# A change to a kernel

A Trainium2 kernel in Tile for eight cores. Each change is traced through the code before it is run; then its result is given, and at the end why.

## The inputs

From the reference program:

~~~python
kernel_name = 'mk_xattn_ffn_d1_seqx_r4_87dd29'
~~~

The reference program's inputs, by name, type and shape, before any split over the cores:

~~~text
x: bfloat16 [4, 512, 512]
ctx_1024: bfloat16 [4, 512, 256]
L0_xattn_in_proj_w: bfloat16 [512, 256]
L0_xattn_conv_w: bfloat16 [512, 4]
L0_xattn_conv_b: bfloat16 [512]
L0_xattn_x_proj_w: bfloat16 [48, 512]
L0_xattn_dt_proj_w: bfloat16 [512, 16]
L0_xattn_dt_proj_b: bfloat16 [512]
L0_xattn_A_log: bfloat16 [512, 16]
L0_xattn_D: bfloat16 [512]
L0_ffn_w_gate: bfloat16 [2048, 512]
L0_ffn_w_up: bfloat16 [2048, 512]
L0_ffn_w_down: bfloat16 [512, 2048]
L0_ffn_ln_weight: bfloat16 [2048]
~~~

## The kernel

This version passes the check below.

~~~python
from concourse import bass, mybir
BF = mybir.dt.bfloat16
F16 = mybir.dt.float16
F32 = mybir.dt.float32
ACT = mybir.ActivationFunctionType
OP = mybir.AluOpType
AX = mybir.AxisListType
RND = 1536.0
FLOOR = 1e-5 * 1e-5 ** 0.5
GROUP = [list(range(8))]
CH = [(0, 256), (256, 128), (384, 128)]
def input_shard_spec():
    full = ("core_a", "core_b", "hbm")
    return {
        "ctx_1024": (("core_b", "hbm"), None, None),
        "L0_xattn_dt_proj_w": ("core_a", None),
        "L0_xattn_dt_proj_b": ("core_a",),
        "L0_xattn_A_log": ("core_a", None),
        "L0_xattn_D": ("core_a",),
        "L0_ffn_w_gate": (full, None),
        "L0_ffn_w_up": (full, None),
        "L0_ffn_w_down": (None, full),
    }
def kernel(tc, ins, outs):
    nc = tc.nc
    out = outs[0]
    x, ctx = ins["x"], ins["ctx_1024"]
    wi_d, cw_d, cb_d = ins["L0_xattn_in_proj_w"], ins["L0_xattn_conv_w"], ins["L0_xattn_conv_b"]
    xpw_d = ins["L0_xattn_x_proj_w"]
    dtw_d, dtb_d = ins["L0_xattn_dt_proj_w"], ins["L0_xattn_dt_proj_b"]
    al_d, D_d = ins["L0_xattn_A_log"], ins["L0_xattn_D"]
    wg_d, wu_d, wd_d, lnw_d = (ins["L0_ffn_w_gate"], ins["L0_ffn_w_up"],
                               ins["L0_ffn_w_down"], ins["L0_ffn_ln_weight"])
    V, S, G, T, SP = nc.vector, nc.scalar, nc.gpsimd, nc.tensor, nc.sync
    with tc.sbuf_pool(name="sb", bufs=1) as sb, \
         tc.sbuf_pool(name="wk", bufs=2) as wk, \
         tc.sbuf_pool(name="stp", bufs=3) as stp, \
         tc.psum_pool(name="pd", bufs=2) as pd, \
         tc.psum_pool(name="py", bufs=1) as py, \
         tc.psum_pool(name="ps", bufs=3) as ps, \
         tc.manual_schedule():
        def psum(shape, dtype=F32):
            return ps.tile(shape, dtype, name="ps_t", tag="ps_t")
        def psum2(shape):
            return pd.tile(shape, F32, name="dB", tag="dB")
        def const(shape, dtype, name, tag=None):
            return sb.tile(shape, dtype, name=name, tag=tag or name)
        wsg = const([128, 8, 3], F32, "wsg")
        wallA = const([128, 8, 2048], BF, "wallA")
        wallB = const([128, 8, 1024], BF, "wallB")
        yzr = [const([128, 2, 8, Lc // 8], BF, f"yzr{i}") for i, (_, Lc) in enumerate(CH)]
        gat = [const([128, 4096 if Lc == 256 else 2048], BF, f"gat{i}") for i, (_, Lc) in enumerate(CH)]
        collective = tc.collective(replica_groups=GROUP, sems=9,
                                   shared_outs=[wsg[:], wallA[:], wallB[:]] + [t[:] for t in yzr + gat])
        cc = collective.__enter__()
        sems = iter(cc.sems)
        def exchange(dst, src, **pattern):
            sem = next(sems)
            inc = cc.remote_dma_broadcast_einops(dst, src, remote_sem=sem, **pattern)
            cc.wait_inc(sem, inc, acquire=[dst])
        warm = const([128, 512], BF, "warm", "t_warm")
        V.memset(warm[:], 0.0)
        ctxn = const([128, 4, 256], BF, "ctxn", "t_h1")
        cr = ctx[0, :, :].rearrange("(c p) d -> p c d", p=128)
        S.dma_start(out=ctxn[:, 0:2, :], in_=cr[:, 0:2, :])
        pid = SP.partition_id()
        own = SP.snap((pid // 4) * 256)
        oth = SP.snap(256 - (pid // 4) * 256)
        zro = SP.snap((pid % 4) * 512 + (pid // 4) * 256)
        wi = const([128, 4, 256], BF, "wi", "t_hl1")
        cw = const([128, 4, 4], BF, "cw")
        cb = const([128, 4], BF, "cb")
        xpw = const([48, 512], BF, "xpw")
        wraw = const([128, 3, 1024], BF, "wraw", "t_x1")
        halves = ((0, own), (1, oth))
        def load(eng, dst, src, off):
            eng.dma_start(out=dst, in_=src[bass.ds(off, 256), :].rearrange("(c p) d -> p c d", p=128))
        for hh, off in halves:
            load(SP, wi[:, 2 * hh:2 * hh + 2, :], wi_d, off)
            load(SP, cw[:, 2 * hh:2 * hh + 2, :], cw_d, off)
        S.dma_start(out=ctxn[:, 2:4, :], in_=cr[:, 2:4, :])
        for hh, off in halves:
            SP.dma_start(out=cb[:, 2 * hh:2 * hh + 2],
                         in_=cb_d[bass.ds(off, 256)].rearrange("(c p) -> p c", p=128))
        zx = const([128, 2, 512], BF, "zx", "t_lnf")
        xflat = x[:, :, :].rearrange("b s d -> (b s) d")
        SP.dma_start(out=zx[:], in_=xflat[bass.ds(zro, 256), :].rearrange("(c p) d -> p c d", p=128))
        for hh, off in halves:
            SP.dma_start(out=xpw[:, 256 * hh:256 * hh + 256], in_=xpw_d[:, bass.ds(off, 256)])
        for m, (w_d, c) in enumerate(((wg_d, 2), (wu_d, 2), (wd_d, 4))):
            SP.dma_start(out=wraw[:, m, :].rearrange("p (c d) -> p c d", c=c),
                         in_=w_d[:, :].rearrange("(c p) d -> p c d", p=128))
        dtw = const([128, 2, 16], BF, "dtw")
        al = const([128, 2, 16], BF, "al")
        Dv = const([128, 2], BF, "Dv")
        dtT = const([33, 2, 128], BF, "dtT")
        V.memset(dtT[:], 0.0)
        ones = const([128, 128], BF, "ones")
        onesf = const([128, 128], F32, "onesf")
        idb = const([128, 128], BF, "idb")
        nid = const([128, 128], BF, "nid")
        idh = const([128, 128], F16, "idh")
        swp = const([128, 128], F32, "swp")
        G.memset(ones[:], 1.0)
        def diag(dst, src, base=0):
            G.affine_select(out=dst, in_=src, pattern=[[-1, 128]], compare_op=OP.is_equal,
                            fill=0.0, base=base, channel_multiplier=1)
        diag(idb[:], ones[:])
        G.dma_start(out=dtw[:], in_=dtw_d[:, :].rearrange("(c p) r -> p c r", p=128))
        G.dma_start(out=dtT[32:33, :, :], in_=dtb_d[:].rearrange("(o c p) -> o c p", o=1, c=2))
        dcw = const([128, 16, 128], BF, "dcw", "t_h0")
        cwf = cw[:].rearrange("p a b -> p (a b)")
        for hh in range(2):
            G.affine_select(out=dcw[:, 8 * hh:8 * hh + 8, :],
                            in_=cwf[:, 8 * hh:8 * hh + 8].unsqueeze(2).broadcast_to([128, 8, 128]),
                            pattern=[[0, 8], [-1, 128]], compare_op=OP.is_equal,
                            fill=0.0, base=0, channel_multiplier=1)
        G.dma_start(out=al[:], in_=al_d[:, :].rearrange("(c p) r -> p c r", p=128))
        G.dma_start(out=Dv[:], in_=D_d[:].rearrange("(c p) -> p c", p=128))
        xd = const([33, 512], BF, "xd")
        G.memset(xd[32:33, :], 1.0)
        G.memset(onesf[:], 1.0)
        mhalf = const([128, 4], F32, "mhalf")
        G.memset(mhalf[:], -0.5)
        phalf = const([128, 1], F32, "phalf")
        G.memset(phalf[:], 0.5)
        idf = const([128, 128], F32, "idf")
        diag(idf[:], onesf[:])
        G.affine_select(out=swp[:, 0:64], in_=onesf[:, 0:64], pattern=[[-1, 64]], compare_op=OP.is_equal,
                        fill=0.0, base=-64, channel_multiplier=1)
        G.affine_select(out=swp[:, 64:128], in_=onesf[:, 0:64], pattern=[[-1, 64]], compare_op=OP.is_equal,
                        fill=0.0, base=0, channel_multiplier=1)
        dD = const([128, 2, 128], BF, "dD")
        G.affine_select(out=dD[:], in_=Dv[:].unsqueeze(2).broadcast_to([128, 2, 128]),
                        pattern=[[0, 2], [-1, 128]], compare_op=OP.is_equal,
                        fill=0.0, base=0, channel_multiplier=1)
        G.tensor_copy(idh[:], idb[:])
        G.tensor_scalar(nid[:], idb[:], -1.0, None, OP.mult)
        pair = const([128, 128], F32, "pair")
        G.tensor_copy(pair[:], idb[:])
        G.tensor_tensor(out=pair[:], in0=pair[:], in1=swp[:], op=OP.add)
        dA0 = [const([128, 4, 256], BF, f"dAr{i}") for i in range(3)]
        dA1 = const([128, 2, 2, 16, 128], BF, "dA1")
        for t in dA0:
            V.memset(t[:, :, 0:1], 0.0)
        for c in range(2):
            V.memset(dA1[:, c, :, :, 0:1], 0.0)
        def filler(ap, n):
            for _ in range(n):
                T.matmul(ap, lhsT=warm[:, 0:128], rhs=warm[:, 0:ap.shape[-1]], start=True, stop=True,
                         skip_group_check=True)
        S.preload_act_table_set("silu_and_others")
        ctxT = const([128, 2, 512], BF, "ctxT", "t_hq1")
        wiT = const([128, 2, 512], BF, "wiT", "t_hqT1")
        pw = psum([128, 512])
        filler(pw[:], 7)
        def transpose_pair(dst, src, base, evac):
            pt = psum([128, 2, 2, 128], BF)
            for dc in range(2):
                for k in range(2):
                    T.transpose(pt[:, dc, k, :], src[:, base + k, dc * 128:dc * 128 + 128], idb[:])
            evac(dst[:, :, base * 128:base * 128 + 256], pt[:].rearrange("p a b c -> p a (b c)"))
        cbf = const([128, 4], F32, "cbf")
        xs = const([128, 4, 516], BF, "xs", "t_hqT0")
        V.memset(xs[:, :, 0:4], 0.0)
        u = const([128, 4, 512], BF, "u")
        def in_proj(c0, et, fill=0):
            p1 = psum([128, 256])
            filler(p1[:], fill)
            for dc in range(2):
                T.matmul(p1[:], lhsT=wiT[:, dc, et * 128:et * 128 + 128],
                         rhs=ctxT[:, dc, c0:c0 + 256], start=dc == 0, stop=dc == 1)
            V.tensor_copy(xs[:, et, 4 + c0:260 + c0], p1[:])
        nconv = [0]
        def conv(c0, et, fill=0):
            nconv[0] += 1
            if nconv[0] % 3:
                p2 = psum2([128, 1, 256])[:, 0, :]
            else:
                p2 = py.tile([128, 2, 256], F32, name="ypt")[:, 0, :]
            filler(p2, fill)
            for j in range(4):
                T.matmul(p2, lhsT=dcw[:, et * 4 + j, :],
                         rhs=xs[:, et, 1 + j + c0:257 + j + c0], start=j == 0, stop=j == 3)
            S.activation(out=u[:, et, c0:c0 + 256], in_=p2, func=ACT.Silu, bias=cbf[:, et:et + 1])
        zst = const([128, 2, 6], F32, "zst")
        zmv = const([128, 2, 2], F32, "zmv")
        zrs = const([128, 2], F32, "zrs")
        zve = const([128, 2], F32, "zve")
        znb = const([128, 2], F32, "znb")
        sz = const([128, 2, 512], BF, "sz")
        def z_silu(et):
            S.activation(out=sz[:, et, :], in_=zx[:, et, :], func=ACT.Silu, scale=zrs[:, et:et + 1],
                         bias=znb[:, et:et + 1])
        transpose_pair(ctxT, ctxn, 0, V.tensor_copy)
        transpose_pair(wiT, wi, 0, S.copy)
        in_proj(0, 0, 3)
        in_proj(0, 1)
        transpose_pair(wiT, wi, 2, S.copy)
        transpose_pair(ctxT, ctxn, 2, V.tensor_copy)
        V.tensor_copy(cbf[:], cb[:])
        conv(0, 0)
        in_proj(0, 2)
        conv(0, 1)
        in_proj(0, 3)
        in_proj(256, 0)
        conv(0, 2)
        in_proj(256, 1)
        conv(0, 3)
        in_proj(256, 2)
        xpT = const([128, 4, 48], BF, "xpT")
        pt = psum([128, 4, 48], BF)
        for et in range(4):
            T.transpose(pt[:, et, :], xpw[:, et * 128:et * 128 + 128], idb[:48, :48])
        V.tensor_copy(xpT[:, :, 0:16], pt[:, :, 0:16])
        V.tensor_copy(xpT[:, :, 16:32], pt[:, :, 32:48])
        V.tensor_copy(xpT[:, :, 32:48], pt[:, :, 16:32])
        conv(256, 0)
        in_proj(256, 3)
        for et in range(2):
            V.bn_stats(out=zst[:, et, :], in_=zx[:, et, :])
        conv(256, 1)
        pt = psum([16, 2, 128], BF)
        for et in range(2):
            T.transpose(pt[:, et, :], dtw[:, et, :], idb[:])
        V.tensor_copy(dtT[0:16, :, :], pt[:])
        for et in range(2):
            V.bn_aggr(out=zmv[:, et, :], in_=zst[:, et, :])
        BTq = const([128, 4, 16, 4], BF, "BTq")
        dgB = [const([128, 2, 16, 128], BF, f"dgB{i}", f"t_dgB{i}") for i in range(2)]
        Cd = nc.dram_tensor("Cd", [16, 512], BF)
        Cb = const([128, 16, 512], BF, "Cb")
        delta = const([128, 2, 512], BF, "delta")
        du = const([128, 2, 512], BF, "du")
        duT = const([128, 4, 256], BF, "duT")
        def x_proj(c0):
            p1 = psum([32, 256])
            for et in range(4):
                T.matmul(p1[:], lhsT=xpT[:, et, 0:32], rhs=u[:, et, c0:c0 + 256], start=et == 0, stop=et == 3)
            V.tensor_copy(xd[0:32, c0:c0 + 256], p1[:])
            SP.dma_start(out=Cd[:, c0:c0 + 256], in_=xd[16:32, c0:c0 + 256])
            for g in range(4 if c0 == 0 else 2):
                n = 4 if c0 == 0 else 8
                SP.dma_start(out=Cb[:, g * n:g * n + n, c0:c0 + 256],
                             in_=Cd[g * n:g * n + n, c0:c0 + 256].unsqueeze(0).broadcast_to([128, n, 256]))
        def b_proj(c0):
            p2 = psum([128, 2, 16])
            for k in range(2):
                lc = c0 // 128 + k
                for et in range(4):
                    T.matmul(p2[:, k, :], lhsT=u[:, et, lc * 128:lc * 128 + 128], rhs=xpT[:, et, 32:48],
                             start=et == 0, stop=et == 3)
            lc = c0 // 128
            V.tensor_copy(BTq[:, lc:lc + 2, :, :], p2[:].unsqueeze(3).broadcast_to([128, 2, 16, 4]))
        def diag_B_vector(lc):
            V.tensor_tensor(out=dgB[lc // 2][:, lc % 2, :, :].rearrange("p n (a b) -> p n a b", b=4),
                            in0=idb[:].rearrange("p (a b) -> p a b", b=4).unsqueeze(1).broadcast_to([128, 16, 32, 4]),
                            in1=BTq[:, lc, :, :].unsqueeze(2).broadcast_to([128, 16, 32, 4]), op=OP.mult)
        def diag_B_pool(lc):
            G.affine_select(out=dgB[lc // 2][:, lc % 2, :, :], in_=BTq[:, lc, :, 0:1].broadcast_to([128, 16, 128]),
                            pattern=[[0, 16], [-1, 128]], compare_op=OP.is_equal,
                            fill=0.0, base=0, channel_multiplier=1)
        def dt_matmul(c0, et):
            p3 = psum([128, 256])
            T.matmul(p3[:], lhsT=dtT[:, et, :], rhs=xd[:, c0:c0 + 256], start=True, stop=True)
            return p3
        sm = [const([128, 256], F32, f"sm{i}") for i in range(2)]
        def softplus(c0, et, p3):
            S.activation(out=sm[et][:], in_=p3[:], func=ACT.Exp)
            S.activation(out=sm[et][:], in_=sm[et][:], func=ACT.Ln, bias=1.0)
            V.scalar_tensor_tensor(out=delta[:, et, c0:c0 + 256], in0=sm[et][:], scalar=80.0,
                                   in1=p3[:], op0=OP.min, op1=OP.max)
            V.tensor_tensor(out=du[:, et, c0:c0 + 256], in0=delta[:, et, c0:c0 + 256],
                            in1=u[:, et, c0:c0 + 256], op=OP.mult)
        def du_transpose(c0, et, evac):
            lc = c0 // 128
            p4 = psum([128, 2, 128], BF)
            for k in range(2):
                T.transpose(p4[:, k, :], du[:, et, (lc + k) * 128:(lc + k) * 128 + 128], idb[:])
            evac(duT[:, lc:lc + 2, et * 128:et * 128 + 128], p4[:])
        wst = const([128, 3], F32, "wst")
        def w_abs(m):
            V.tensor_reduce(out=wst[:, m:m + 1], in_=wraw[:, m, :], axis=AX.X, op=OP.add, apply_absolute_value=True)
        x_proj(0)
        V.tensor_scalar(zve[:], zmv[:, :, 1], 1e-5, None, OP.add)
        G.tensor_tensor(out=zrs[:], in0=zve[:], in1=mhalf[:, 0:2], op=OP.pow)
        conv(256, 2)
        b_proj(0)
        diag_B_pool(1)
        p3 = dt_matmul(0, 0)
        conv(256, 3)
        for et in range(2):
            V.scalar_tensor_tensor(out=znb[:, et:et + 1], in0=zmv[:, et, 0:1], scalar=-1.0, in1=zrs[:, et:et + 1],
                                   op0=OP.mult, op1=OP.mult)
        diag_B_vector(0)
        z_silu(0)
        z_silu(1)
        S.preload_act_table_set("natural_log_exp_and_others")
        Aneg = const([128, 2, 16], F32, "Aneg")
        b_proj(256)
        diag_B_pool(2)
        S.activation(out=Aneg[:], in_=al[:], func=ACT.Exp)
        w_abs(0)
        V.tensor_scalar(Aneg[:], Aneg[:], -1.0, None, OP.mult)
        softplus(0, 0, p3)
        du_transpose(0, 0, V.tensor_copy)
        p3 = dt_matmul(0, 1)
        diag_B_pool(3)
        xr = []
        for ci, (c0, Lc) in enumerate(CH):
            nr = Lc // 8
            t = const([128, 512], BF, f"xr{ci}", "t_warm" if ci == 3 else None)
            if nr < 32:
                G.memset(t[:], 0.0)
            for b in range(4):
                SP.dma_start(out=t[b * nr:b * nr + nr, :],
                             in_=x[b, c0:c0 + Lc, :].rearrange("(l r) d -> l r d", r=8)[:, bass.ds(pid, 1), :])
            xr.append(t)
        lnf = const([128, 1024], BF, "lnf", "t_lnf")
        for h in range(2):
            SP.dma_start(out=lnf[h * 64:h * 64 + 64, :],
                         in_=lnw_d[h * 1024:h * 1024 + 1024].partition_broadcast(64))
        wmean = const([128, 3], F32, "wmean")
        wth = const([128, 2, 3], F32, "wth")
        wpos = const([128, 3, 1024], BF, "wpos", "t_hl0")
        wneg = const([128, 3, 1024], BF, "wneg", "t_hq0")
        wsA = const([128, 2, 1024], BF, "wsA", "t_hh2")
        wsB = const([128, 1024], BF, "wsB", "t_hq2")
        def w_stats():
            p1 = psum([128, 24])
            T.matmul(p1[:], lhsT=onesf[:], rhs=wsg[:].rearrange("p r f -> p (r f)"), start=True, stop=True)
            V.tensor_reduce(out=wmean[:], in_=p1[:].rearrange("p (r f) -> p f r", f=3), axis=AX.X, op=OP.add)
            V.tensor_scalar(wmean[:], wmean[:], 1.0 / 1048576.0, 1e-5, OP.mult, OP.max)
            V.tensor_scalar(wth[:, 0, :], wmean[:], 0.5, None, OP.mult)
            V.tensor_scalar(wth[:, 1, :], wmean[:], -0.5, None, OP.mult)
        def w_tern(m):
            V.tensor_scalar(wpos[:, m, :], wraw[:, m, :], wth[:, 0, m:m + 1], None, OP.is_gt)
            V.tensor_scalar(wneg[:, m, :], wraw[:, m, :], wth[:, 1, m:m + 1], None, OP.is_lt)
        def w_send(m, half):
            pw = psum([128, 4, 128])
            for q in range(4):
                if m < 2:
                    c = (q % 2) * 512 + (half * 2 + q // 2) * 128
                else:
                    c = q * 256 + half * 128
                T.matmul(pw[:, q, :], lhsT=wpos[:, m, c:c + 128], rhs=idb[:], start=True, stop=False)
                T.matmul(pw[:, q, :], lhsT=wneg[:, m, c:c + 128], rhs=nid[:], start=False, stop=True)
            dst = wsA[:, m, half * 512:half * 512 + 512] if m < 2 else wsB[:, half * 512:half * 512 + 512]
            S.copy(dst, pw[:].rearrange("p a b -> p (a b)"))
        def w_gather(m):
            if m == 1:
                exchange(wallA[:], wsA[:].rearrange("p a b -> p (a b)"), repeat="R p f -> S p R f")
            else:
                exchange(wallB[:], wsB[:], repeat="R p f -> S p R f")
        dAc = const([128, 2, 2, 16], F32, "dAc")
        carry = const([128, 2, 2, 16], BF, "carry")
        last = const([128, 2, 2, 16], BF, "last")
        steps = [(0, et, g, 4) for et in range(2) for g in range(4)]
        steps += [(c, et, g, 8) for c in (1, 2) for et in range(2) for g in range(2)]
        dB, st, pr, ypt = {}, {}, {}, {}
        yz = [const([128, 8, 2, Lc // 8], BF, f"yz{i}") for i, (_, Lc) in enumerate(CH)]
        def make_dB(i, fill=1):
            c, et, g, n = steps[i]
            c0, Lc = CH[c]
            t = dB[i] = psum2([128, n, Lc])
            hn = n // 2
            filler(t[:, 0:hn, :].rearrange("p a b -> p (a b)"), fill)
            for k in range(2):
                n0 = g * n + k * hn
                bank = t[:, k * hn:k * hn + hn, :]
                if c > 0:
                    T.matmul(bank[:, :, 0], lhsT=idb[:], rhs=carry[:, c - 1, et, n0:n0 + hn], start=True, stop=False,
                             skip_group_check=True)
                nl = Lc // 128
                for l in range(nl):
                    L = c0 // 128 + l
                    T.matmul(bank[:, :, l * 128:l * 128 + 128], lhsT=duT[:, L, et * 128:et * 128 + 128],
                             rhs=dgB[L // 2][:, L % 2, n0:n0 + hn, :], start=c == 0 and l == 0, stop=l == nl - 1,
                             skip_group_check=True)
        def make_dA0(i):
            c, et, g, n = steps[i]
            a = dA0[i % 3]
            for k in range(n):
                S.activation(out=a[:, k, 1:256], in_=delta[:, et, 1:256], func=ACT.Exp,
                             scale=Aneg[:, et, g * n + k:g * n + k + 1])
        def make_dA1(et, n0, n1):
            for k in range(n0, n1):
                S.activation(out=dA1[:, :, et, k, 1:128],
                             in_=delta[:, et, 256:512].rearrange("p (c l) -> p c l", c=2)[:, :, 1:128],
                             func=ACT.Exp, scale=Aneg[:, et, k:k + 1])
        def make_dAc():
            for c in range(2):
                l = 256 + 128 * c
                V.tensor_tensor(out=dAc[:, c, :, :], in0=Aneg[:],
                                in1=delta[:, :, l:l + 1].broadcast_to([128, 2, 16]), op=OP.mult)
            S.activation(out=dAc[:], in_=dAc[:], func=ACT.Exp)
        def scan(i):
            c, et, g, n = steps[i]
            Lc = CH[c][1]
            a = dA0[i % 3][:] if c == 0 else dA1[:, c - 1, et, g * n:g * n + n, :]
            s = st[i] = stp.tile([128, n, Lc], BF, name="st")
            V.tensor_tensor_scan(out=s[:].rearrange("p a b -> p (a b)"),
                                 data0=a.rearrange("p a b -> p (a b)"),
                                 data1=dB[i][:].rearrange("p a b -> p (a b)"),
                                 initial=0.0, op0=OP.mult, op1=OP.add)
        def keep_last(i):
            c, et, g, n = steps[i]
            if c < 2:
                V.tensor_copy(last[:, c, et, g * n:g * n + n], st[i][:, :, CH[c][1] - 1])
        def make_carry(c, et):
            V.tensor_tensor(out=carry[:, c, et, :], in0=last[:, c, et, :], in1=dAc[:, c, et, :], op=OP.mult)
        def times_C(i, eng):
            c, et, g, n = steps[i]
            c0, Lc = CH[c]
            p = pr[i] = wk.tile([128, n, Lc], BF, name="pr")
            eng.tensor_tensor(out=p[:], in0=st[i][:], in1=Cb[:, g * n:g * n + n, c0:c0 + Lc], op=OP.mult)
        def reduce_n(i):
            c, et, g, n = steps[i]
            c0, Lc = CH[c]
            if g == 0 and et == 0:
                ypt[c] = py.tile([128, 2, 256], F32, name="ypt")
            y = ypt[c][:, et, 0:Lc]
            if g == 0:
                T.matmul(y, lhsT=dD[:, et, :], rhs=u[:, et, c0:c0 + Lc], start=True, stop=False)
            last = (g + 1) * n == 16
            for k in range(n):
                T.matmul(y, lhsT=idb[:], rhs=pr[i][:, k, :], start=False, stop=last and k == n - 1)
        def gate(c, et):
            c0, Lc = CH[c]
            V.tensor_tensor(out=yz[c][:, :, et, :], in0=ypt[c][:, et, 0:Lc].rearrange("p (l s) -> p s l", s=8),
                            in1=sz[:, et, c0:c0 + Lc].rearrange("p (l s) -> p s l", s=8), op=OP.mult)
        def send_y(c):
            exchange(yzr[c][:], yz[c][:], rearrange="R p S t l -> S p t R l")
        class Ffn:
            def __init__(self, c):
                self.c, self.nr = c, CH[c][1] // 8
                self.fold = self.nr == 16
                self.W = 1024 if self.fold else 2048
                f = str(c)
                self.s = const([128, 32], F32, "fs" + f)
                self.t = const([128, 12], F32, "ft" + f)
                if c == 0:
                    self.h = const([128, 2048], BF, "h0", "t_h0")
                    self.hl = const([128, 3072], BF, "hl0", "t_hl0")
                    self.hq = const([128, 3072], F16, "hq0", "t_hq0")
                    self.hqT = const([128, 16, 129], BF, "hqT0", "t_hqT0")
                elif c == 1:
                    self.h = const([128, 1024], BF, "h1", "t_h1")
                    self.hl = const([128, 1024], BF, "hl1", "t_hl1")
                    self.hq = const([128, 1024], F16, "hq1", "t_hq1")
                    self.hqT = const([128, 8, 128], BF, "hqT1", "t_hqT1")
                else:
                    hh = const([128, 2, 1024], BF, "hh2", "t_hh2")
                    self.h, self.hl = hh[:, 0, :], hh[:, 1, :]
                    self.hq = const([128, 1024], F16, "hq2", "t_hq2")
                    self.hqT = const([128, 8, 128], BF, "hqT2", "u")
                self.x1 = x1s[:, c, :]
                self.ln = lnf if self.fold else lnw
            def k(self, a, b=None):
                return self.s[:, a:a + 1 if b is None else b]
            def x_rows(self, two):
                c, nr = self.c, self.nr
                if two:
                    t = psum2([128, 2, 512])
                    self.px = [t[:, 0, :], t[:, 1, :]]
                else:
                    self.px = [psum([128, 512])[:]]
                M = 4 * nr
                for p in self.px:
                    for d in range(2 if self.fold else 1):
                        o = p[d * M:d * M + M, :]
                        T.matmul(o, lhsT=idb[:, :M], rhs=xr[c][:], start=True, stop=False, skip_group_check=True)
                        for h in range(2):
                            for t in range(2):
                                e0 = (h * 2 + t) * 128
                                T.matmul(o[:, e0:e0 + 128],
                                         lhsT=yzr[c][:, t, 4 * h:4 * h + 4, :].rearrange("p b l -> p (b l)"),
                                         rhs=idb[:], start=False, stop=h == 1 and t == 1, skip_group_check=True)
                S.activation(out=self.x1, in_=self.px[-1], func=ACT.Identity, accum_out=self.t[:, 0:1])
            def x_max(self):
                k = self.k
                V.tensor_reduce(out=k(1), in_=self.px[0], axis=AX.X, op=OP.max)
                V.tensor_reduce(out=k(2), in_=self.px[0], axis=AX.X, op=OP.min)
            def x_quant(self, quant):
                k, x1 = self.k, self.x1
                V.tensor_scalar(k(3), self.t[:, 0:1], -1.0 / 512.0, None, OP.mult)
                V.scalar_tensor_tensor(out=k(5), in0=k(2), scalar=-1.0, in1=k(3), op0=OP.mult, op1=OP.subtract)
                V.scalar_tensor_tensor(out=k(6), in0=k(1), scalar=k(3), in1=k(5), op0=OP.add, op1=OP.max)
                V.tensor_scalar(k(7), k(6), FLOOR, 1.0 / 127.0, OP.max, OP.mult)
                V.reciprocal(k(8), k(7))
                V.tensor_scalar(k(9), k(3), k(8), RND, OP.mult, OP.add)
                self.xq = wk.tile([128, 512], F16, name="xq")
                if quant is V:
                    V.tensor_scalar(self.xq[:], x1, k(8), k(9), OP.mult, OP.add)
                else:
                    S.activation(out=self.xq[:], in_=x1, func=ACT.Identity, scale=k(8), bias=k(9))
                sq = const([128, 512], BF, "sq", "xpw")
                S.activation(out=sq[:], in_=x1, func=ACT.Square, bias=k(3), accum_out=self.t[:, 1:2])
            def x_trans(self, evac):
                pt = psum([128, 4, 128], F16)
                for q in range(4):
                    T.transpose(pt[:, q, :], self.xq[:, q * 128:q * 128 + 128], idh[:])
                self.xqT = wk.tile([128, 4, 128], BF, name="xqT")
                if evac is V:
                    V.tensor_scalar(self.xqT[:], pt[:], -RND, None, OP.add)
                else:
                    S.activation(out=self.xqT[:], in_=pt[:], func=ACT.Copy, bias=-RND)
            def x_scale(self):
                k = self.k
                V.tensor_scalar(k(11), self.t[:, 1:2], 1.0 / 512.0, 1e-5, OP.mult, OP.add)
                G.tensor_tensor(out=k(12), in0=k(11), in1=mhalf[:, 0:1], op=OP.pow)
            def x_scale2(self):
                k = self.k
                V.tensor_scalar(k(13, 15), wmean[:, 0:2], k(7), k(12), OP.mult, OP.mult)
                V.tensor_scalar(k(15), k(14), k(14), 1e6, OP.mult, OP.mult)
                V.reciprocal(k(16), k(15))
            def gate_up(self, j, both, tile):
                for m in both:
                    o = tile[m]
                    for q in range(4):
                        sl = slice(m * 1024 + q * 256, m * 1024 + q * 256 + 256)
                        if self.fold:
                            for d in range(2):
                                r = d * 4 + 2 * j
                                T.matmul(o[d * 64:d * 64 + 64, :], lhsT=self.xqT[:, q, d * 64:d * 64 + 64],
                                         rhs=wallA[:, r:r + 2, sl], start=q == 0, stop=q == 3)
                        else:
                            T.matmul(o, lhsT=self.xqT[:, q, :], rhs=wallA[:, 2 * j:2 * j + 2, sl],
                                     start=q == 0, stop=q == 3)
            def glu_act(self, j, tile, evac):
                sl = slice(j * 512, j * 512 + 512)
                S.activation(out=self.hl[:, sl], in_=tile[0], func=ACT.Silu, scale=self.k(13))
                if evac:
                    S.copy(self.h[:, sl], tile[1])
                self.up = self.h[:, sl] if evac else tile[1]
            def glu_mul(self, j, mul, up):
                sl = slice(j * 512, j * 512 + 512)
                V.tensor_tensor(out=self.h[:, sl], in0=up, in1=self.hl[:, sl], op=OP.mult)
                sq = const([128, 512], BF, "sq", "xpw")
                S.activation(out=sq[:], in_=self.h[:, sl], func=ACT.Square, accum_out=self.t[:, 4 + j:5 + j])
                mul.tensor_tensor(out=self.hl[:, sl], in0=self.h[:, sl], in1=self.ln[:, sl], op=OP.mult)
            def glu_max(self, j):
                k = self.k
                sl = slice(j * 512, j * 512 + 512)
                V.tensor_reduce(out=k(17), in_=self.hl[:, sl], axis=AX.X, op=OP.max, apply_absolute_value=True)
                if j == 0:
                    V.tensor_scalar(k(21), k(17), 1.0 / 127.0, None, OP.mult)
                else:
                    V.scalar_tensor_tensor(out=k(21 + j), in0=k(17), scalar=1.0 / 127.0, in1=k(20 + j),
                                           op0=OP.mult, op1=OP.max)
            def h_stats(self):
                k = self.k
                nj = self.W // 512
                pt = psum([128, 2])
                for j in range(nj):
                    T.matmul(pt[:, 0:1], lhsT=pair[:] if self.fold else idf[:], rhs=self.t[:, 4 + j:5 + j],
                             start=j == 0, stop=j == nj - 1)
                V.tensor_scalar(k(27), pt[:, 0:1], 1.0 / 2048.0, k(16), OP.mult, OP.add)
                G.tensor_tensor(out=self.t[:, 8:9], in0=k(27), in1=phalf[:, 0:1], op=OP.pow)
                G.tensor_tensor(out=self.t[:, 9:10], in0=k(27), in1=mhalf[:, 0:1], op=OP.pow)
            def h_quant(self):
                k = self.k
                nj = self.W // 512
                m = k(20 + nj)
                if self.fold:
                    pt = psum([128, 2])
                    T.matmul(pt[:, 0:1], lhsT=swp[:], rhs=m, start=True, stop=True)
                    V.tensor_tensor(out=k(25), in0=m, in1=pt[:, 0:1], op=OP.max)
                    m = k(25)
                V.scalar_tensor_tensor(out=k(26), in0=self.t[:, 8:9], scalar=1e-5 / 127.0, in1=m,
                                       op0=OP.mult, op1=OP.max)
                V.reciprocal(k(28), k(26))
                n = self.W // 2
                for p in range(2):
                    V.tensor_scalar(self.hq[:, p * n:p * n + n], self.hl[:, p * n:p * n + n], k(28), RND, OP.mult, OP.add)
                V.tensor_scalar(k(30), k(26), wmean[:, 2:3], self.t[:, 9:10], OP.mult, OP.mult)
            def h_trans(self, q4, evac):
                pt = psum([128, 4, 128], F16)
                for q in range(4):
                    c = (q4 * 4 + q) * 128
                    T.transpose(pt[:, q, :], self.hq[:, c:c + 128], idh[:])
                o = self.hqT[:, q4 * 4:q4 * 4 + 4, 0:128]
                if evac is V:
                    V.tensor_scalar(o, pt[:], -RND, None, OP.add)
                else:
                    S.activation(out=o, in_=pt[:], func=ACT.Copy, bias=-RND)
            def down(self):
                if self.fold:
                    po = self.po = psum([128, 256])
                    for q in range(16):
                        d, kk = (q % 2), q // 2
                        r = d * 8 + kk
                        for ch in range(2):
                            T.matmul(po[ch * 64:ch * 64 + 64, :], lhsT=self.hqT[:, kk, d * 64:d * 64 + 64],
                                     rhs=wallB[:, r // 2, (r % 2) * 512 + ch * 256:(r % 2) * 512 + ch * 256 + 256],
                                     start=q == 0, stop=q == 15)
                else:
                    po = self.po = psum([128, 512])
                    for r in range(16):
                        T.matmul(po[:], lhsT=self.hqT[:, r, 0:128],
                                 rhs=wallB[:, r // 2, (r % 2) * 512:(r % 2) * 512 + 512],
                                 start=r == 0, stop=r == 15)
            def finish(self):
                k, c, nr = self.k, self.c, self.nr
                c0, Lc = CH[c]
                if self.fold:
                    ot = wk.tile([128, 256], BF, name="ot")
                    for d in range(2):
                        sl = slice(d * 64, d * 64 + 64)
                        V.scalar_tensor_tensor(out=ot[sl, :], in0=self.po[sl, :], scalar=self.s[sl, 30:31],
                                               in1=self.x1[sl, d * 256:d * 256 + 256], op0=OP.mult, op1=OP.add)
                else:
                    ot = wk.tile([128, 512], BF, name="ot")
                    V.scalar_tensor_tensor(out=ot[:], in0=self.po[:], scalar=k(30), in1=self.x1,
                                           op0=OP.mult, op1=OP.add)
                exchange(gat[c][:].rearrange("p (r f) -> p r f", r=8), ot[:], repeat="R p f -> S p R f")
                for d in range(2 if self.fold else 1):
                    cs = slice(d * 256, d * 256 + 256) if self.fold else slice(0, 512)
                    for b in range(4):
                        p0 = d * 64 + b * nr
                        (S if c == 2 and d == 0 else SP).dma_start(
                            out=out[b, c0:c0 + Lc, cs].rearrange("(l r) d -> l r d", r=8),
                            in_=gat[c][p0:p0 + nr, :].rearrange("l (r f) -> l r f", r=8))
        F = [None] * 3
        x1s = None
        def body(i, pool=True, fill=1):
            if i + 1 < len(steps) and i + 1 not in dB:
                make_dB(i + 1, fill)
            scan(i)
            if i > 0:
                keep_last(i - 1)
            times_C(i, G if pool else V)
            if i > 0:
                reduce_n(i - 1)
        make_dA0(0)
        make_dB(0)
        softplus(0, 1, p3)
        make_dA0(1)
        x_proj(256)
        du_transpose(0, 1, V.tensor_copy)
        body(0, fill=2)
        w_abs(1)
        p3 = dt_matmul(256, 0)
        p4 = dt_matmul(256, 1)
        make_dA0(2)
        softplus(256, 0, p3)
        softplus(256, 1, p4)
        body(1, fill=2)
        w_abs(2)
        exchange(wsg[:], wst[:], repeat="R p f -> S p R f")
        du_transpose(256, 0, V.tensor_copy)
        du_transpose(256, 1, V.tensor_copy)
        make_dAc()
        make_dA0(3)
        body(2, fill=2)
        make_dA0(4)
        w_stats()
        w_tern(0)
        w_send(0, 0)
        w_send(0, 1)
        body(3, fill=2)
        make_dA0(5)
        w_tern(1)
        w_send(1, 0)
        w_send(1, 1)
        body(4)
        make_dA0(6)
        w_gather(1)
        body(5)
        make_carry(0, 0)
        make_dA0(7)
        w_tern(2)
        w_send(2, 0)
        w_send(2, 1)
        body(6)
        gate(0, 0)
        make_dA1(0, 0, 8)
        body(7, pool=False)
        make_dA1(0, 8, 16)
        lnw = const([128, 4096], BF, "lnw", "t_dgB0")
        body(8)
        gate(0, 1)
        send_y(0)
        w_gather(2)
        make_carry(0, 1)
        make_dA1(1, 0, 8)
        x1s = const([128, 3, 512], F32, "x1s", "t_x1")
        F[0] = Ffn(0)
        body(9)
        SP.dma_start(out=lnw[:, 0:2048], in_=lnw_d[:].partition_broadcast(128))
        F[0].x_rows(False)
        make_dA1(1, 8, 16)
        F[0].x_max()
        body(10)
        make_carry(1, 0)
        F[0].x_quant(S)
        S.preload_act_table_set("silu_and_others")
        F[0].x_scale()
        body(11, fill=0)
        gate(1, 0)
        F[0].x_trans(S)
        def gu(f, j, evac, pool=False):
            if pool:
                t = psum2([128, 2, 512])
                t0 = [t[:, 0, :], t[:, 1, :]]
            else:
                t0 = [psum([128, 512])[:] for _ in range(2)]
            F[f].gate_up(j, (0, 1), t0)
            F[f].glu_act(j, t0, evac)
            return F[f].up
        F[0].x_scale2()
        up0 = gu(0, 0, True)
        body(12, fill=0)
        make_carry(1, 1)
        F[0].glu_mul(0, V, up0)
        up1 = gu(0, 1, True)
        gate(1, 1)
        send_y(1)
        F[1] = Ffn(1)
        body(13, fill=0)
        F[0].glu_mul(1, V, up1)
        up2 = gu(0, 2, True)
        F[0].glu_max(0)
        F[1].x_rows(False)
        body(14, fill=0)
        F[0].glu_mul(2, V, up2)
        F[1].x_max()
        gate(2, 0)
        F[1].x_quant(S)
        up3 = gu(0, 3, True)
        F[1].x_scale()
        body(15, pool=False)
        reduce_n(15)
        F[0].glu_mul(3, G, up3)
        F[1].x_trans(S)
        F[1].x_scale2()
        F[0].glu_max(1)
        gate(2, 1)
        send_y(2)
        F[2] = Ffn(2)
        up0 = gu(1, 0, False, True)
        F[0].glu_max(2)
        F[1].glu_mul(0, G, up0)
        F[0].glu_max(3)
        up1 = gu(1, 1, False, True)
        F[2].x_rows(False)
        F[2].x_max()
        F[0].h_stats()
        F[2].x_quant(V)
        F[1].glu_mul(1, G, up1)
        F[0].h_quant()
        F[2].x_trans(V)
        F[2].x_scale()
        F[0].h_trans(0, S)
        F[0].h_trans(1, S)
        F[2].x_scale2()
        up0 = gu(2, 0, False, True)
        F[0].h_trans(2, S)
        F[0].h_trans(3, V)
        F[1].glu_max(0)
        F[1].glu_max(1)
        up1 = gu(2, 1, False, True)
        F[2].glu_mul(0, V, up0)
        F[0].down()
        F[2].glu_max(0)
        F[1].h_stats()
        F[2].glu_mul(1, V, up1)
        F[1].h_quant()
        F[2].glu_max(1)
        F[2].h_stats()
        F[2].h_quant()
        F[0].finish()
        for q in range(2):
            F[1].h_trans(q, S if q % 2 else V)
        F[1].down()
        for q in range(2):
            F[2].h_trans(q, S if q % 2 else V)
        F[2].down()
        F[1].finish()
        F[2].finish()
        collective.__exit__(None, None, None)
~~~

## The check

Each version is built for the chip and then run in the instruction-level simulator with its race detector on. The run must end, and the outputs must be finite and agree with the reference within bounds. A version can fail by a data race, a semaphore race, a deadlock, NaN or inf, wrong values, a read of memory that it has not written, or a refusal by the build. The simulator fills memory that was never written with NaN and refuses most reads of bytes that still belong to an earlier tile. Tile gives a tile its slot at its first write; tiles of one tag take their slots in the order in which the code first writes them, while other ready work may be reordered; a deadlock over slots is found when the kernel is built.

## Change 1, to the kernel above

~~~diff
--- before.py
+++ after.py
@@ -558,7 +558,7 @@
                 V.tensor_scalar(k(27), pt[:, 0:1], 1.0 / 2048.0, k(16), OP.mult, OP.add)
                 G.tensor_tensor(out=self.t[:, 8:9], in0=k(27), in1=phalf[:, 0:1], op=OP.pow)
                 G.tensor_tensor(out=self.t[:, 9:10], in0=k(27), in1=mhalf[:, 0:1], op=OP.pow)
-            def h_quant(self):
+            def h_scale(self):
                 k = self.k
                 nj = self.W // 512
                 m = k(20 + nj)
@@ -570,6 +570,8 @@
                 V.scalar_tensor_tensor(out=k(26), in0=self.t[:, 8:9], scalar=1e-5 / 127.0, in1=m,
                                        op0=OP.mult, op1=OP.max)
                 V.reciprocal(k(28), k(26))
+            def h_quant(self):
+                k = self.k
                 n = self.W // 2
                 for p in range(2):
                     V.tensor_scalar(self.hq[:, p * n:p * n + n], self.hl[:, p * n:p * n + n], k(28), RND, OP.mult, OP.add)
@@ -645,15 +647,15 @@
         make_dA0(2)
         softplus(256, 0, p3)
         softplus(256, 1, p4)
+        make_dA0(3)
         body(1, fill=2)
         w_abs(2)
         exchange(wsg[:], wst[:], repeat="R p f -> S p R f")
         du_transpose(256, 0, V.tensor_copy)
         du_transpose(256, 1, V.tensor_copy)
-        make_dAc()
-        make_dA0(3)
         body(2, fill=2)
         make_dA0(4)
+        make_dAc()
         w_stats()
         w_tern(0)
         w_send(0, 0)
@@ -684,21 +686,18 @@
         w_gather(2)
         make_carry(0, 1)
         make_dA1(1, 0, 8)
+        make_dA1(1, 8, 16)
+        S.preload_act_table_set("silu_and_others")
         x1s = const([128, 3, 512], F32, "x1s", "t_x1")
         F[0] = Ffn(0)
         body(9)
         SP.dma_start(out=lnw[:, 0:2048], in_=lnw_d[:].partition_broadcast(128))
         F[0].x_rows(False)
-        make_dA1(1, 8, 16)
+        body(10, fill=2)
+        make_carry(1, 0)
         F[0].x_max()
-        body(10)
-        make_carry(1, 0)
-        F[0].x_quant(S)
-        S.preload_act_table_set("silu_and_others")
+        F[0].x_quant(V)
         F[0].x_scale()
-        body(11, fill=0)
-        gate(1, 0)
-        F[0].x_trans(S)
         def gu(f, j, evac, pool=False):
             if pool:
                 t = psum2([128, 2, 512])
@@ -708,74 +707,78 @@
             F[f].gate_up(j, (0, 1), t0)
             F[f].glu_act(j, t0, evac)
             return F[f].up
+        body(11)
+        F[0].x_trans(S)
+        gate(1, 0)
         F[0].x_scale2()
         up0 = gu(0, 0, True)
         body(12, fill=0)
         make_carry(1, 1)
-        F[0].glu_mul(0, V, up0)
-        up1 = gu(0, 1, True)
         gate(1, 1)
         send_y(1)
+        up1 = gu(0, 1, True)
+        F[0].glu_mul(0, V, up0)
         F[1] = Ffn(1)
         body(13, fill=0)
+        up2 = gu(0, 2, True)
         F[0].glu_mul(1, V, up1)
-        up2 = gu(0, 2, True)
         F[0].glu_max(0)
         F[1].x_rows(False)
+        up3 = gu(0, 3, True)
         body(14, fill=0)
+        F[1].x_max()
         F[0].glu_mul(2, V, up2)
-        F[1].x_max()
+        F[1].x_quant(V)
         gate(2, 0)
-        F[1].x_quant(S)
-        up3 = gu(0, 3, True)
         F[1].x_scale()
+        F[0].glu_mul(3, V, up3)
+        F[0].glu_max(1)
+        F[1].x_trans(S)
+        F[0].glu_max(2)
+        up0 = gu(1, 0, True)
+        F[0].glu_max(3)
         body(15, pool=False)
+        F[1].x_scale2()
+        F[0].h_stats()
         reduce_n(15)
-        F[0].glu_mul(3, G, up3)
-        F[1].x_trans(S)
-        F[1].x_scale2()
-        F[0].glu_max(1)
+        F[0].h_scale()
+        F[0].h_quant()
         gate(2, 1)
         send_y(2)
         F[2] = Ffn(2)
-        up0 = gu(1, 0, False, True)
-        F[0].glu_max(2)
-        F[1].glu_mul(0, G, up0)
-        F[0].glu_max(3)
-        up1 = gu(1, 1, False, True)
+        up1 = gu(1, 1, True)
+        for q in range(4):
+            F[0].h_trans(q, S if q % 2 else V)
+        F[1].glu_mul(0, V, up0)
         F[2].x_rows(False)
+        F[1].glu_max(0)
+        F[0].down()
+        F[1].glu_mul(1, V, up1)
         F[2].x_max()
-        F[0].h_stats()
         F[2].x_quant(V)
-        F[1].glu_mul(1, G, up1)
-        F[0].h_quant()
-        F[2].x_trans(V)
         F[2].x_scale()
-        F[0].h_trans(0, S)
-        F[0].h_trans(1, S)
+        F[2].x_trans(S)
+        F[1].glu_max(1)
         F[2].x_scale2()
         up0 = gu(2, 0, False, True)
-        F[0].h_trans(2, S)
-        F[0].h_trans(3, V)
-        F[1].glu_max(0)
-        F[1].glu_max(1)
+        F[1].h_stats()
+        F[1].h_scale()
+        F[1].h_quant()
+        F[0].finish()
         up1 = gu(2, 1, False, True)
+        for q in range(2):
+            F[1].h_trans(q, S if q % 2 else V)
         F[2].glu_mul(0, V, up0)
-        F[0].down()
+        F[1].down()
         F[2].glu_max(0)
-        F[1].h_stats()
         F[2].glu_mul(1, V, up1)
-        F[1].h_quant()
         F[2].glu_max(1)
         F[2].h_stats()
+        F[1].finish()
+        F[2].h_scale()
         F[2].h_quant()
-        F[0].finish()
-        for q in range(2):
-            F[1].h_trans(q, S if q % 2 else V)
-        F[1].down()
         for q in range(2):
             F[2].h_trans(q, S if q % 2 else V)
         F[2].down()
-        F[1].finish()
         F[2].finish()
         collective.__exit__(None, None, None)
~~~

### Trace

1. The hunks in order.
 - `h_quant` is split. The part up to `V.reciprocal(k(28), k(26))` becomes `h_scale`; the rest keeps the name and rebinds `k`.
 - `make_dA0(3)` moves before `body(1)` (buffer `dA0[0]`), and `make_dAc()` moves after `body(2)` (`dAc`, reading `delta`).
 - `make_dA1(1, 8, 16)` and the silu preload move before `body(9)`. `body(10)` gets `fill=2`, and `F[0].x_max` and `x_quant` follow it, now on V.
 - `body(11)` gets `fill=1` (pd banks). `F[0].x_trans` and `gate(1, 0)` come after it.
 - From `body(12)` to the end, the `gu`, `glu_mul`, `x_*`, `h_*`, `down` and `finish` calls are reordered. `gu(1, …)` moves from tag `dB` to `ps_t` with evacuation. Among the buffers touched are `ps_t` (3 slots), `dB` (2 slots), `fs*`, `ft*`, `h*`, `hl*`, `hq*`.

2. Split of `h_quant`. Does either half lose a name? `h_scale` defines `k`, `nj` and `m`. `h_quant` uses `k`, `n`, `self.t` and `wmean`, and none of `nj`, `m`, `pt`. `k(28)` and `k(26)` are written by `h_scale`. The calls are `F[0].h_scale(); F[0].h_quant()`, then the same pair for `F[1]` and for `F[2]`, so each scale precedes its quantisation.

3. `make_dA0(3)` early: does it overwrite live data? It writes `dA0[3 % 3]` = `dA0[0]`, last read by `scan(0)` in `body(0)`, an earlier line. `scan(1)` reads `dA0[1]` and `scan(2)` reads `dA0[2]`. `make_dA0(4)`, after `body(2)`, writes `dA0[1]`, read by `scan(1)` in `body(1)`. Each write follows its old reader in the code, so the tracked dependence covers it.

4. `make_dAc` late: it needs `delta` at columns 256 and 384, written by `softplus(256, 0/1)` before `body(1)`. Its first reader is `make_carry(0, 0)` after `body(5)`, so it is in time.

5. `make_dA1(1, 8, 16)` reads `delta` and `Aneg`, long since written, and fills `dA1[:, :, 1, 8:16]`, first read by `scan(11)`. No `ACT.Exp` follows the silu preload: `make_dA0(7)` is before `body(6)`. The later S functions are Identity, Square, Copy and Silu. The Trainium skill's ScalarE page says a function missing from the active set gives wrong results, and that the back end puts a load where one is needed; nothing here is missing.

6. Carries. `make_dB(12)` in `body(11)` reads `carry[:, 1, 0, 0:8]`. `keep_last(8)` is in `body(9)` and `keep_last(9)` in `body(10)`; `make_carry(1, 0)` follows `body(10)` and precedes `body(11)`. `make_dB(14)` in `body(13)` reads `carry[:, 1, 1]`; `keep_last(11)` is in `body(12)`, followed by `make_carry(1, 1)`. Both hold.

7. Fill changes. Do extra fillers spoil an accumulation? A filler writes bank 0 of the `dB` tile with `start=True`. For `c > 0` the carry matmul then has `start=True`. By the Trainium skill's PSUM page, that clears the bits of the whole bank over the written quadrants, so the `duT` matmuls add on column 0 of each state and overwrite elsewhere. The filler values do not survive.

8. `py` has one slot. `ypt[2]` is first written by `reduce_n(12)` in `body(13)`. The last reader of `ypt[1]` is `gate(1, 1)`, after `body(12)`, which contains `reduce_n(11)`. `gate(2, 0)` comes after `body(14)`, where `reduce_n(13)` closes et 0. `gate(2, 1)` comes after `reduce_n(15)`. No slot cycle.

9. `ps_t` has three slots. The tight stretch is `F[1].x_rows(False)`, which holds one tile until `x_max`, then `up3 = gu(0, 3, True)`, which takes two, then `body(14)`, which takes none from `ps`, then `F[1].x_max()`. That is three live tiles; the next request, in `F[1].x_trans(S)`, comes after the release. With `evac` true both `gu` tiles are read inside `glu_act`, so nothing is held across calls. This closes. For `dB`, `gu(2, 0, …)` and `gu(2, 1, …)` hold two slots, after `scan(14)` and `scan(15)`.

10. `x_quant(V)` for `F[0]` and `F[1]`: `V.tensor_scalar(self.xq[:], x1, k(8), k(9), …)` takes an SBUF float32 source and two float32 `[128, 1]` scalars, both written just above it. It is legal.

11. Now the per-block scalars against their readers. `glu_act` reads `scale=self.k(13)`; the only writer is `V.tensor_scalar(k(13, 15), …)` in `x_scale2`.
 - `F[0]`: `F[0].x_scale2()` stands directly before `up0 = gu(0, 0, True)`. Good.
 - `F[2]`: `F[2].x_scale2()` stands before `up0 = gu(2, 0, False, True)`. Good.
 - `F[1]`: the new order is `F[1].x_scale()`, `F[0].glu_mul(3, V, up3)`, `F[0].glu_max(1)`, `F[1].x_trans(S)`, `F[0].glu_max(2)`, `up0 = gu(1, 0, True)`, `F[0].glu_max(3)`, `body(15, pool=False)`, `F[1].x_scale2()`. Here `gu(1, 0)` comes before `x_scale2`.

12. Does anything else write column 13 of that tile first? `self.s = const([128, 32], F32, "fs1")` has a tag of its own with one slot, so no earlier tile lies there. There is no memset of it. `x_max` writes columns 1 and 2, `x_quant` 3 and 5 to 9, and `x_scale` 11 and 12. Columns 13 and 14 come only from `x_scale2`. A tracked dependence can only look back at writes already made: the later `x_scale2` becomes a write after the read, so it is placed behind the activation. Under `tc.manual_schedule()` each engine's written order stands, and even a reorder across engines would have to keep that dependence.

13. The consequence: `S.activation(out=self.hl[:, sl], in_=tile[0], func=ACT.Silu, scale=self.k(13))` for `F[1]`, `j = 0` reads 128 float32 scalars that no instruction wrote. The simulator has NaN there, so `hl1[:, 0:512]` would become NaN and pass through `glu_mul` into the output of chunk 1. The same happens on all eight cores. `gu(1, 1, True)` comes after `x_scale2` and is sound.

14. Remaining places. `F[0].h_stats` needs `k(16)`, written by `F[0].x_scale2`, and `t[:, 4:8]`, of which `glu_mul(3, V, up3)` is the last writer, before `body(15)`; in order. `F[0].h_scale` needs `k(24)`, from `glu_max(3)`, also earlier. `F[1].h_stats` follows both `F[1].glu_mul` calls. `F[0].finish` precedes `F[1].finish` and `F[2].finish`, so the `exchange` order on `sems` (wsg, A, y0, B, y1, y2, gat0, gat1, gat2) keeps nine entries, one each.

15. Weighing: slots, carries, PSUM groups and semaphores hold. The one fault is certain on every schedule: the first gate activation of `F[1]` reads `fs1` column 13 before its only writer. The first event is the read of never-written memory; NaN in `hl1` is its immediate result and the second-best label. The forecast is a failure by an unwritten read.

Verdict before the run: it reads memory that it has not written, or goes out of bounds (chance of passing: 3 in 100).

### Result

The version read memory that it had not written, or went out of bounds.

~~~text
concourse.bass_interp.WorkerFailure: Worker process crashed during simulation: 1 (exit code 1), 2 (exit code 1), 5 (exit code 1), 6 (exit code 1), 7 (exit code 1)
Worker 1 raised RuntimeError: Attempt to read data for sbuf tensor fs1_931 (id: 121) accessed memory that's uninitialized
(The other workers' errors are in this exception's `raised`, and on stderr.)
~~~

## Trying a fix

Steps 11 to 13 found it: `fs1_931` is tile `fs1`, the scalars of `F[1]`. The message names no column; `k(13)` in `gu(1, 0, True)` matches. The repair puts `F[1].x_scale2()` after `F[1].x_scale()` and before that call.

~~~diff
--- before.py
+++ after.py
@@ -736,8 +736,8 @@
         F[1].x_trans(S)
         F[0].glu_max(2)
+        F[1].x_scale2()
         up0 = gu(1, 0, True)
         F[0].glu_max(3)
         body(15, pool=False)
-        F[1].x_scale2()
         F[0].h_stats()
         reduce_n(15)
~~~

With the move, columns 13 and 14 of `fs1` are written before `glu_act` reads them; their inputs `k(7)`, `k(12)` and `wmean` are already there. The moved call takes no PSUM slot, and its wait for Pool's `k(12)` depends only on earlier lines, so no cycle arises. `F[2]` already has the right order. The remaining risk is a fault further on that the crash hid; the slots and scalars recounted there hold. Chance of passing: 90 in 100.

The patched version passed the check.

The pass confirms that running `F[1].x_scale2()` ahead of `gu(1, 0, True)` suffices in the simulator. Of the two columns named before the run, `glu_act` reads only `k(13)`; `k(14)` feeds `k(15)` inside `x_scale2`. As for hardware, the patched version was not run on a chip. The patch cures the fault by ordering the writer before its reader. It gives up only the place of `F[1].x_scale2()` behind `body(15, pool=False)`. Splitting the matmuls of `gu` from its activation, and moving only the activation behind `F[1].x_scale2()`, would be another place to mend.

## Why change 1 failed

The deciding rule comes from the code and the check: a tracked dependence orders a read only behind a write earlier in the code, and the simulator refused this read of unwritten bytes. The kernel before the change had `F[1].x_scale2()` before `up0 = gu(1, 0, False, True)`, which protected this read.

A chip would be harmed (not run): whatever SBUF held would scale the `j = 0` part of the gate of chunk 1.

The trace in hindsight. Step 11 decided it, by setting `up0 = gu(1, 0, True)` against the later `F[1].x_scale2()`; step 12 closed the escape by finding no other writer of column 13 of `fs1`. The message confirms the tile but not the column. The patched version passed with only `F[1].x_scale2()` moved; this supports the order found in step 11, and steps 2 to 10 and 14 for the lines it shares with the failing version. Step 13's NaN spread was not run, since the simulator stopped at the read; its claim about all eight cores rests on their running the same lines, while the message lists five workers and gives the error of one.

To carry over. When a reorder interleaves several blocks that share method names, check for each block that everything an instruction reads, such as the scalar column an activation takes as `scale`, is written for that same block earlier in the code.
